# Final residual and layer-norm pass: pair indices loaded two rounds ahead into halves of the index tiles, pair gathers paced directly by the vector engine, and the normalisation step reordered

A Trainium2 kernel in raw Bass, reviewed for correctness before it was run.

## The reference

~~~python
import numpy as np
import jax
import jax.numpy as jnp
def _softmax(x, axis=-1):
    return jax.nn.softmax(x, axis=axis)
def _gelu(x):
    return jax.nn.gelu(x, approximate=True)
def _silu(x):
    return jax.nn.silu(x)
def _sigmoid(x):
    return jax.nn.sigmoid(x)
def _layernorm(x, axis=-1, eps=1e-05):
    m = jnp.mean(x, axis=axis, keepdims=True)
    v = jnp.var(x, axis=axis, keepdims=True)
    return (x - m) / jnp.sqrt(v + eps)
def _scatter_add(tgt, idx, src, axis=0):
    return tgt.at[idx].add(src)
def _segment_sum(src, seg, n):
    return jax.ops.segment_sum(src, seg, n)
kernel_name = 'mk_gnn_resnorm_d1_gnn_r32_f652a3'
def setup_inputs(seed: int=0):
    np.random.seed(seed)
    _w = jnp.asarray
    def _rec_inputs():
        import jax
        import jax.numpy as jnp
        _gk = jax.random.key(seed)
        x = -0.0005121 + 1.001 * jax.random.normal(jax.random.fold_in(_gk, 1), (50000, 64), jnp.float32)
        src = jax.random.randint(jax.random.fold_in(_gk, 2), (50000,), 0, 50000, jnp.int32)
        dst = jnp.minimum((50000 * jax.random.uniform(jax.random.fold_in(_gk, 3), (50000,)) ** 2.0).astype(jnp.int32), 49999)
        _o = jnp.argsort(dst, stable=True)
        src = src[_o]
        dst = dst[_o]
        return (x, src, dst)
    x, src, dst = _rec_inputs()
    def _L0_gnn_setup():
        import jax, jax.numpy as jnp
        import numpy as np
        N = 50000
        E = 25000
        D = 64
        L = 3
        def _edge_conv(x, src, dst, w1, bb1, w2, bb2):
            xi = x[dst]
            xj = x[src]
            m = jnp.concatenate([xi, xj - xi], axis=-1)
            h = jax.nn.relu(m @ w1 + bb1) @ w2 + bb2
            agg = jax.ops.segment_sum(h, dst, num_segments=N)
            cnt = jax.ops.segment_sum(jnp.ones((dst.shape[0],), h.dtype), dst, num_segments=N)
            return agg / jnp.maximum(cnt, 1.0)[:, None]
        key = jax.random.key(seed)
        k_x, k_e, k_w1, k_w2 = jax.random.split(key, 4)
        s = 0.05
        x = jax.random.normal(k_x, (N, D), jnp.float32)
        edge_index = jax.random.randint(k_e, (2, E), 0, N)
        W1 = jax.random.normal(k_w1, (L, 2 * D, 4 * D), jnp.float32) * s
        b1 = jnp.zeros((L, 4 * D), jnp.float32)
        W2 = jax.random.normal(k_w2, (L, 4 * D, D), jnp.float32) * s
        b2 = jnp.zeros((L, D), jnp.float32)
        return {'x': x, 'edge_index': edge_index, 'W1': W1, 'b1': b1, 'W2': W2, 'b2': b2}
    _L0_gnn_all = _L0_gnn_setup()
    _L0_gnn_in = {k: v for k, v in _L0_gnn_all.items() if k in ('W1', 'b1', 'W2', 'b2')}
    del _L0_gnn_all
    return {'x': x, 'src': src, 'dst': dst, 'L0_gnn_W1': _L0_gnn_in['W1'], 'L0_gnn_b1': _L0_gnn_in['b1'], 'L0_gnn_W2': _L0_gnn_in['W2'], 'L0_gnn_b2': _L0_gnn_in['b2']}
def reference(x, src, dst, L0_gnn_W1, L0_gnn_b1, L0_gnn_W2, L0_gnn_b2):
    import jax
    import jax.numpy as jnp
    def _L0_gnn_ref(x, edge_index, W1, b1, W2, b2):
        import jax, jax.numpy as jnp
        import numpy as np
        N = 50000
        E = 25000
        D = 64
        L = 3
        def _edge_conv(x, src, dst, w1, bb1, w2, bb2):
            xi = x[dst]
            xj = x[src]
            m = jnp.concatenate([xi, xj - xi], axis=-1)
            h = jax.nn.relu(m @ w1 + bb1) @ w2 + bb2
            agg = jax.ops.segment_sum(h, dst, num_segments=N)
            cnt = jax.ops.segment_sum(jnp.ones((dst.shape[0],), h.dtype), dst, num_segments=N)
            return agg / jnp.maximum(cnt, 1.0)[:, None]
        src = edge_index[0]
        dst = edge_index[1]
        for l in range(L):
            x = _edge_conv(x, src, dst, W1[l], b1[l], W2[l], b2[l])
            if l < L - 1:
                x = jax.nn.relu(x)
        return x
    edge_index = jnp.stack([src, dst])
    x = _layernorm(x + _L0_gnn_ref(x, edge_index, L0_gnn_W1, L0_gnn_b1, L0_gnn_W2, L0_gnn_b2), axis=-1)
    return x
_drawn_inputs = setup_inputs
def setup_inputs(seed=0):
    import zlib
    import numpy as np
    out = dict(_drawn_inputs(seed))
    spreads = {'L0_gnn_b1': (0.0, 0.1), 'L0_gnn_b2': (0.0, 0.1)}
    factors = {'L0_gnn_W1': 2.722}
    for name, (base, spread) in spreads.items():
        noise = np.random.default_rng([zlib.crc32(name.encode()), seed]).standard_normal(out[name].shape)
        drawn = base * np.exp(spread * noise) if base else spread * noise
        out[name] = jnp.asarray(drawn.astype(out[name].dtype))
    for name, factor in factors.items():
        out[name] = (out[name] * factor).astype(out[name].dtype)
    return out
~~~

## The kernel before

This version passed the check below.

Parts that the change does not touch are left out, as marked.

~~~python
from contextlib import ExitStack
import concourse.bass as bass
from concourse import mybir
F32 = mybir.dt.float32
BF16 = mybir.dt.bfloat16
I32 = mybir.dt.int32
I16 = mybir.dt.int16
U8 = mybir.dt.uint8
ALU = mybir.AluOpType
ACT = mybir.ActivationFunctionType
AX = mybir.AxisListType
P = 128
N = 50000
E = 50000
D = 64
HID = 256
HH = HID // P
L = 3
T = 4
G = T * P
NG = -(-max(N, E) // G)
R = NG * G
ZERO_ROW = R
W = D + 2
PITCH = 2 * D + 2
COUNT = D
SLOTS = 4
STEPS = NG // SLOTS
EPS = 1e-5
XT_SLOTS = 7
XT_ROUNDS = NG // XT_SLOTS
CHUNK = R // XT_ROUNDS
OH = 8
OH_ROUNDS = NG * T // OH
def uses(k):
    return -(-(NG - k) // SLOTS)
def program(nc, x, src, dst, dst_next, dst_prev, dst_line, dst_line_back, w1, b1, w2, b2, out):
    ctx = ExitStack()
    with ctx:
        def sb(name, shape, dt=F32):
            return ctx.enter_context(nc.sbuf_tensor(name, shape, dt))
        def ps(name, shape):
            return ctx.enter_context(nc.psum_tensor(name, shape, F32))
        def sem(name):
            return ctx.enter_context(nc.semaphore(name))
        def sems(name, n):
            return [sem(f"{name}{k}") for k in range(n)]
        node_table = nc.dram_tensor("node_table", [R, W], F32).ap()
        xi_rows = nc.dram_tensor("xi_rows", [R, D], F32).ap()
        edge_rows = [nc.dram_tensor(f"edge_rows{l}", [R + 1, D if l < L - 1 else 2 * D], F32).ap() for l in range(L)]
        goes_on = nc.dram_tensor("goes_on", [2, R], U8).ap()
        def by_group(table):
            return table[0:R, :].rearrange("(g p t) d -> g p (t d)", p=P, t=T)
        ident = sb("ident", [P, P])
        before = sb("before", [P, NG])
# ... lines 56 to 104 left out
        inv = [sb(f"inv{k}", [P, 2, T]) for k in range(2)]
        total_of = [sb(f"total_of{k}", [P, T]) for k in range(SLOTS)]
        neg_mean = [sb(f"neg_mean{k}", [P, T]) for k in range(SLOTS)]
        var = [sb(f"var{k}", [P, 3, T]) for k in range(2)]
# ... lines 109 to 117 left out
        edges_in = sem("edges_in")
        weights_in = sem("weights_in")
        zero_row_in = sem("zero_row_in")
        constants = sem("constants")
        index_made = sem("index_made")
        parts_cut = sem("parts_cut")
        parts_made = sem("parts_made")
        weights_made = sem("weights_made")
        zeros_made = sem("zeros_made")
        onehot_made = sem("onehot_made")
        onehot_used = sem("onehot_used")
        counted = sem("counted")
        totals_made = sem("totals_made")
        prefixed = sem("prefixed")
        upto_step = sem("upto_step")
        facts_turned = sem("facts_turned")
        place_made = sem("place_made")
        facts_made = sem("facts_made")
        xt_loaded = sems("xt_loaded", XT_SLOTS)
        xt_filled = sem("xt_filled")
        xt_stored = sems("xt_stored", XT_SLOTS)
        line_in = sem("line_in")
        line_compared = sem("line_compared")
        line_stored = sem("line_stored")
        runs_in = sem("runs_in")
        run_end_made = sem("run_end_made")
        idx_loaded = sems("idx_loaded", SLOTS)
        gathered = sems("gathered", SLOTS)
        near_loaded = sems("near_loaded", SLOTS)
        xi_stored = sems("xi_stored", SLOTS)
        turned = sem("turned")
        places_kept = sem("places_kept")
        feat_copied = sem("feat_copied")
        feat_filled = sem("feat_filled")
        hidden_made = sem("hidden_made")
        hidden_kept = sem("hidden_kept")
        value_made = sem("value_made")
        value_kept = sem("value_kept")
        summed = sem("summed")
        half_back = sem("half_back")
        back = sem("back")
        inv_step = sem("inv_step")
        rows_made = sem("rows_made")
        made_stored = sems("made_stored", SLOTS)
        behind_row_in = sem("behind_row_in")
        carried = sem("carried")
        behind_made = sem("behind_made")
        first_made = sem("first_made")
        pairs_added = sem("pairs_added")
        centred = sem("centred")
        cen_made = sem("cen_made")
        squared = sem("squared")
        root_made = sem("root_made")
        inv_made = sem("inv_made")
        passed = {e.engine: sem(name) for name, e in
                  (("passed_pool", nc.gpsimd), ("passed_sp", nc.sync), ("passed_dve", nc.vector), ("passed_pe", nc.tensor))}
        block = ctx.enter_context(nc.Block())
        def wait(eng, semaphore, value):
            if not isinstance(value, int) or value > 0:
                eng.wait_ge(semaphore, value)
        def exists(n):
            return not isinstance(n, int) or 0 <= n < NG
        def over_groups(eng, step, lag=0, first=1):
            for i in range(first):
                for k in range(SLOTS):
                    step(i, k)
            with eng.Fori(first, STEPS) as i:
                for k in range(SLOTS):
                    step(i, k)
            for n in range(STEPS * SLOTS, NG + lag):
                step(n // SLOTS, n % SLOTS)
        def wait_alone(eng, semaphore, value):
            wait(eng, semaphore, value)
            if not isinstance(value, int):
                eng.sem_inc(passed[eng.engine], 1)
        def slot_of(k, lag):
            return (k - lag) % SLOTS
        def slot_uses(i, k, lag):
            return i if k >= lag else i - 1
        assert SLOTS == 4
        def place_of(l, n):
            return NG - 1 - n if l == 1 else n
        def cols(n):
            return bass.ds(n * T, T)
        def edge_range(l, n):
            return (same_run_back if l == 1 else same_run)[:, bass.ds(n * G, G)]
        def along(l, ap):
            return ap[:, ::-1] if l == 1 else ap
        @block.sync
        def _(sp):
            sp.dma_start(dst_i[:, :], dst).then_inc(dst_in, 16)
            for a, ap in enumerate((dst_line, dst_line_back)):
                sp.dma_start(line[:, a, :], bass.AP(ap.tensor, 0, [[G, NG], [1, G + 1]])).then_inc(line_in, 16)
            sp.wait_ge(index_made, 1)
            sp.wait_ge(edges_in, 48)
            def first(i, k):
                n = i * SLOTS + k
                if exists(n):
                    wait(sp, xi_stored[k], 16 * i)
                    sp.dma_start(idx[k][:, :], dst_row[:, cols(n)]).then_inc(idx_loaded[k], 16)
                if exists(n - 2):
                    s = slot_of(k, 2)
                    sp.wait_ge(gathered[s], 16 * T * (slot_uses(i, k, 2) + 1))
                    if isinstance(n, int) and n - 2 + SLOTS >= NG:
                        sp.dma_start(idx[s][:, :], src_i[:, cols(s)]).then_inc(idx_loaded[s], 16)
                    sp.dma_start(by_group(xi_rows)[bass.ds(n - 2, 1), :, :].rearrange("a p (t d) -> p (a t) d", t=T),
                                 rows[s][:, :, 0:D]).then_inc(xi_stored[s], 16)
            over_groups(sp, first, lag=2)
            for l in range(L):
                near = by_group(xi_rows if l == 0 else edge_rows[l - 1])
                index = (src_i, end_of, start_of)[l]
                def load_index(i, k):
                    sp.dma_start(idx[k][:, :], index[:, cols(place_of(l, i * SLOTS + k))]).then_inc(idx_loaded[k], 16)
                def load_near(i, k):
                    sp.dma_start(rows[k][:, :, 0:D],
                                 near[bass.ds(place_of(l, i * SLOTS + k), 1), :, :].rearrange("a p (t d) -> p (a t) d", t=T))\
                        .then_inc(near_loaded[k], 16)
                if l == 0:
                    for k in range(SLOTS):
                        sp.wait_ge(xi_stored[k], 16 * uses(k))
                else:
                    if l == 1:
                        sp.wait_ge(places_kept, NG)
                    sp.wait_ge(turned, l * NG)
                    for k in range(SLOTS):
                        load_index(0, k)
                    for k in range(SLOTS):
                        sp.wait_ge(made_stored[k], 16 * uses(k) * l)
                for k in range(SLOTS):
                    load_near(0, k)
                if l == 1:
                    sp.dma_start(same_run[COUNT:COUNT + 1, G:R + G], same_run[COUNT + 1:COUNT + 2, G:R + G])\
                        .then_inc(behind_row_in, 16)
                def load(i, k):
                    if isinstance(i, int) and i == 0:
                        return
                    n = i * SLOTS + k
                    wait_alone(sp, turned, l * NG + n - SLOTS + 1)
                    if l == 0:
                        wait_alone(sp, places_kept, n - SLOTS + 1)
                    load_index(i, k)
                    load_near(i, k)
                over_groups(sp, load)
            def load_pair(i, k):
                n = i * SLOTS + k
                if isinstance(i, int) and i == 0:
                    sp.wait_ge(turned, L * NG)
                wait(sp, pairs_added, 2 * (n - SLOTS + 1))
                sp.dma_start(idx[k][:, 0:2], pair_row[:, bass.ds(n * 2, 2)]).then_inc(idx_loaded[k], 16)
                sp.dma_start(flat[k][:, T * D:2 * T * D], by_group(x)[bass.ds(n, 1), :, :].rearrange("a p n -> p (a n)"))\
                    .then_inc(near_loaded[k], 16)
            sp.wait_ge(facts_made, 3)
            over_groups(sp, load_pair)
            for k in range(SLOTS):
                sp.wait_ge(made_stored[k], 16 * uses(k) * (L + 1))
        @block.gpsimd
        def _(pool):
            pool.memset(w2_sb[:, :, :, :], 0.0)
            pool.memset(ident[:, :], 0.0)
            pool.memset(before[:, :], 1.0)
            pool.memset(eps[:, :], EPS)
            pool.memset(zeros16[:, :], 0.0)
            pool.iota(iota_lo[:, :], [[1, G]], base=0, channel_multiplier=0, allow_small_or_imprecise_dtypes=True)
            pool.iota(iota_hi[:, :], [[1, NG]], base=0, channel_multiplier=0, allow_small_or_imprecise_dtypes=True)
            pool.drain().then_inc(constants, 1)
            pool.affine_select(out=ident[:, :], in_=ident[:, :], compare_op=ALU.not_equal, fill=1.0,
                               base=0, pattern=[[-1, P]], channel_multiplier=1).then_inc(constants, 1)
            pool.affine_select(out=before[:, :], in_=before[:, :], compare_op=ALU.is_gt, fill=0.0,
                               base=0, pattern=[[1, NG]], channel_multiplier=-1).then_inc(constants, 1)
            def gather(table, turn, tiles, ready, places):
                last_row = pool.to_reg(table.shape[0] - 1)
                def step(i, k):
                    if isinstance(i, int) and i == 0:
                        ready(k)
                    wait_alone(pool, idx_loaded[k], 16 * (turn * uses(k) + i + 1))
                    for t in range(tiles):
                        pool.indirect_dma_start(
                            out=places(k, t), out_offset=None, in_=table,
                            in_offset=bass.IndirectOffsetOnAxis(ap=idx[k][:, t:t + 1], axis=0),
                            bounds_check=last_row).then_inc(gathered[k], 16)
                over_groups(pool, step)
            def nothing(k):
                pass
            def nodes_ready(k):
                if k == 0:
                    for j in range(XT_SLOTS):
                        pool.wait_ge(xt_stored[j], 16 * XT_ROUNDS)
            def edges_ready(l):
                def ready(k):
                    if k == 0:
                        pool.wait_ge(zero_row_in, 16 * L)
                        for j in range(SLOTS):
                            pool.wait_ge(made_stored[j], 16 * uses(j) * (l + 1))
                return ready
            def near_half(k, t):
                return rows[k][:, t, 0:D]
            def far_half(k, t):
                return rows[k][:, t, D:2 * D]
            def far_half_and_places(k, t):
                return rows[k][:, t, D:D + W]
            def pair(k, a):
                return flat[k][:, a * 2 * D:(a + 1) * 2 * D]
            gather(x, 0, T, nothing, near_half)
            gather(node_table, 1, T, nodes_ready, far_half_and_places)
            gather(edge_rows[0], 2, T, edges_ready(0), far_half)
            gather(edge_rows[1], 3, T, edges_ready(1), far_half)
            gather(edge_rows[2], 4, T // 2, edges_ready(2), pair)
        @block.tensor
        def _(pe):
            pe.wait_ge(constants, 1)
            pe.matmul(count_ps, zeros16[:, 0:NG], zeros16[:, :], start=True, stop=False)
            with pe.Fori(0, OH_ROUNDS) as i:
                for h in range(2):
                    pe.wait_ge(onehot_made, i * 2 + h + 1)
                    for t in range(OH // 2):
                        last = pe.matmul(count_ps, oh_hi[:, h, t, :], oh_lo[:, h, t, :], start=False, stop=False)
                    last.then_inc(onehot_used, 1)
            pe.matmul(count_ps, zeros16[:, 0:NG], zeros16[:, :], start=False, stop=True).then_inc(counted, 1)
            pe.wait_ge(constants, 3)
            pe.wait_ge(totals_made, 1)
            pe.matmul(prefix_ps, before[0:NG, :], total[:, :], start=True, stop=True).then_inc(prefixed, 1)
            for a, steps in enumerate((4, 5, 11, 11)):
                pe.wait_ge(upto_step, steps)
                for t in range(T):
                    last = pe.transpose(facts_ps[a][:, t, :], facts[:, a, t:G:T], ident[0:NG, 0:NG])
                last.then_inc(facts_turned, 1)
            pe.wait_ge(weights_made, 2)
            pe.wait_ge(weights_in, 16 * (2 + L + 2))
            for l in range(L):
                at = l * NG
                def stages(i, k):
                    n = i * SLOTS + k
                    if exists(n):
                        pe.wait_ge(gathered[k], 16 * T * ((l + 1) * uses(k) + i + 1))
                        pe.wait_ge(near_loaded[k], 16 * (l * uses(k) + i + 1))
                        wait(pe, feat_copied, at + n - 1)
                        if l:
                            wait(pe, feat_filled, at - NG + n - 1)
                        for t in range(T):
                            last = pe.transpose(feat_ps[k % 2][:, t:G:T], rows[k][:, t, 0:2 * D], ident[:, :])
                        last.then_inc(turned, 1)
                    def first_half_back():
                        if l == L - 1 and exists(n - 4):
                            wait(pe, rows_made, at + n - 4)
                            wait_alone(pe, summed, at + n - 3)
                            for t in range(T):
                                last = pe.transpose(back_ps[:, t, 0:D], sums[k % 2][0:D, 1 + t:G + 1:T], ident[0:D, 0:D])
                            last.then_inc(half_back, 1)
                    draining = isinstance(n, int) and n > NG - 1
                    if not draining:
                        first_half_back()
                    if exists(n - 1):
                        b = (k - 1) % 2
                        pe.wait_ge(feat_copied, at + n)
                        if l:
                            pe.wait_ge(feat_filled, at - NG + n)
                        wait(pe, hidden_kept, 2 * (at + n - 2))
                        for h in range(HH):
                            pe.matmul(hidden_ps[b][:, h, :], w1_sb[:, l, h * P:(h + 1) * P], feat[b][:, :],
                                      start=True, stop=True).then_inc(hidden_made, 1)
                    def sums_back():
                        if l < L - 1 and exists(n - 3):
                            wait(pe, rows_made, at + n - 3)
                            pe.wait_ge(summed, at + n - 2)
                            for t in range(T):
# ... lines 383 to 391 left out
                    def second_product():
                        if exists(n - 2):
                            b = k % 2
                            width = D + 1 if l < L - 1 else D
                            pe.wait_ge(hidden_kept, 2 * (at + n - 1))
                            wait(pe, value_kept, at + n - 2)
                            for h in range(HH):
                                last = pe.matmul(value_ps[0:width, :], w2_sb[:, l, h, 0:width], hidden[b][:, h, :],
# ... lines 400 to 410 left out
        def _(act):
# ... lines 412 to 421 left out
            for l in range(L):
                act.dma_start(edge_rows[l][ZERO_ROW:ZERO_ROW + 1, :], zeros16[0:1, 0:2 * edge_rows[l].shape[1]].bitcast(F32))\
                    .then_inc(zero_row_in, 16)
            def table(i):
                for k in range(XT_SLOTS):
                    wait(act, xt_stored[k], 16 * i)
                    act.dma_start(xt[k][:, :, 0:D],
                                  by_group(x)[bass.ds(i * XT_SLOTS + k, 1), :, :].rearrange("a p (t d) -> p (a t) d", t=T))\
# ... lines 430 to 435 left out
                act.dma_start(same_run[0:D + 1, bass.ds(i * CHUNK, CHUNK)],
                              goes_on[0:1, bass.ds(i * CHUNK, CHUNK)].broadcast_to([D + 1, CHUNK])).then_inc(runs_in, 16)
                act.dma_start(same_run[D + 1:P, bass.ds(i * CHUNK + G, CHUNK)],
                              goes_on[0:1, bass.ds(i * CHUNK, CHUNK)].broadcast_to([P - D - 1, CHUNK])).then_inc(runs_in, 16)
                act.dma_start(same_run_back[:, bass.ds(i * CHUNK, CHUNK)],
                              goes_on[1:2, bass.ds(i * CHUNK, CHUNK)].broadcast_to([D + 1, CHUNK])).then_inc(runs_in, 16)
                if isinstance(i, int) and i == 0:
                    act.wait_ge(place_made, 2)
# ... lines 444 to 455 left out
            for l in range(L):
                at = l * NG
                def stages(i, k):
                    n = i * SLOTS + k
                    if exists(n):
                        wait(act, hidden_made, 2 * (at + n - 1))
                        act.wait_ge(turned, at + n + 1)
                        p0 = D if l else 0
                        act.activation(feat[k % 2][p0:P, :], feat_ps[k % 2][p0:P, :], ACT.Copy)\
                            .then_inc(feat_copied, 1)
                    if exists(n - 1):
                        b = (k - 1) % 2
                        wait(act, value_made, at + n - 2)
                        for h in range(HH):
                            act.wait_ge(hidden_made, 2 * (at + n - 1) + h + 1)
                            act.activation(hidden[b][:, h, :], hidden_ps[b][:, h, :], ACT.Relu,
                                           bias=b1_sb[:, l * HH + h:l * HH + h + 1]).then_inc(hidden_kept, 1)
                    def keep_value():
                        if exists(n - 2):
                            b = k % 2
                            width = D + 1 if l < L - 1 else D
                            wait(act, summed, at + n - 3)
                            act.wait_ge(value_made, at + n - 1)
                            act.activation(value[b][0:width, :], value_ps[0:width, :], ACT.Identity,
# ... lines 480 to 483 left out
                    if l == L - 1 and exists(n - 4):
                        wait(act, made_stored[k], 16 * (l * uses(k) + slot_uses(i, k, 4)))
                        act.wait_ge(back, at + n - 3)
                        act.activation(made[k][:, :], back_ps[:, :, :].rearrange("p t d -> p (t d)"), ACT.Copy)\
# ... lines 488 to 491 left out
                    if exists(n - lag):
                        s, width = slot_of(k, lag), edge_rows[l].shape[1]
                        act.wait_ge(rows_made, at + n - lag + 1)
                        act.dma_start(by_group(edge_rows[l])[bass.ds(place_of(l, n - lag), 1), :, :].rearrange("a p n -> p (a n)"),
                                      made[s][:, 0:T * width]).then_inc(made_stored[s], 16)
                over_groups(act, stages, lag=3 if l < L - 1 else 4)
            def norm(i, k):
                n = i * SLOTS + k
                if exists(n):
                    b = k % 2
                    wait(act, inv_made, n - 1)
                    act.wait_ge(centred, n + 1)
                    for t in range(T):
                        wait(act, squared, T * n + t)
                        act.activation(sq[:, :], res[k][:, t, :], ACT.Square, bias=neg_mean[k][:, t:t + 1],
                                       accum_out=var[b][:, 0, t:t + 1]).then_inc(squared, 1)
                    act.wait_ge(squared, T * (n + 1))
                    act.activation(var[b][:, 1, :], var[b][:, 0, :], ACT.Sqrt, bias=eps[:, :], scale=1.0 / D)\
# ... lines 510 to 517 left out
        def _(dve):
            dve.memset(b2_sb[D:D + 1, :], 1.0).then_inc(weights_made, 1)
            dve.wait_ge(dst_in, 16)
            dve.tensor_scalar(dst_row[:, :], dst_i[:, :], N - 1, None, ALU.min).then_inc(index_made, 1)
            dve.tensor_scalar(hi_i[:, :], dst_i[:, :], 9, None, ALU.logical_shift_right).then_inc(parts_cut, 1)
            dve.tensor_scalar(lo_i[:, :], dst_i[:, :], G - 1, None, ALU.bitwise_and).then_inc(parts_cut, 1)
            dve.wait_ge(parts_cut, 2)
            dve.tensor_copy(hi[:, :], hi_i[:, :]).then_inc(parts_made, 1)
# ... lines 526 to 535 left out
            def onehot(i):
                for h in range(2):
                    wait(dve, onehot_used, i * 2 + h - 1)
                    dve.tensor_tensor(oh_hi[:, h, :, :], iota_hi[:, :].unsqueeze(1).broadcast_to([P, q, NG]),
                                      hi[:, bass.ds(i * OH + h * q, q)].unsqueeze(2).broadcast_to([P, q, NG]),
# ... lines 541 to 552 left out
            dve.wait_ge(upto_step, 1)
            dve.tensor_scalar(upto[:, 1:G + 1], count_ps, upto[:, 0:1], None, ALU.add).then_inc(upto_step, 1)
            dve.wait_ge(upto_step, 2)
            dve.tensor_tensor(has[:, :], upto[:, 1:G + 1], upto[:, 0:G], ALU.is_gt).then_inc(upto_step, 1)
            dve.wait_ge(upto_step, 3)
            for a, (first, off) in enumerate(((1, -1.0), (0, 0.0))):
                dve.scalar_tensor_tensor(facts[:, a, :], upto[:, first:first + G], off - ZERO_ROW, has[:, :],
                                         ALU.add, ALU.mult).then_inc(upto_step, 1)
            for a in range(2):
                dve.wait_ge(facts_turned, a + 1)
                dve.tensor_scalar(place_t[:, a, :, :].rearrange("p h t -> p t h"), facts_ps[a], float(ZERO_ROW), None,
                                  ALU.add).then_inc(place_made, 1)
            dve.tensor_tensor(recip[:, :], upto[:, 1:G + 1], upto[:, 0:G], ALU.subtract).then_inc(upto_step, 1)
            dve.tensor_scalar(lone[:, :], has[:, 1:G:2], -1.0, 1.0, ALU.mult, ALU.add).then_inc(upto_step, 1)
            dve.wait_ge(upto_step, 7)
            dve.tensor_scalar(recip[:, :], recip[:, :], 1.0, None, ALU.max).then_inc(upto_step, 1)
            dve.tensor_tensor(facts[:, 3, 0:G:2], facts[:, 0, 0:G:2], lone[:, :], ALU.mult).then_inc(upto_step, 1)
            dve.wait_ge(upto_step, 9)
            dve.tensor_tensor(facts[:, 3, 0:G:2], facts[:, 3, 0:G:2], facts[:, 0, 1:G:2], ALU.add)
            dve.reciprocal(recip[:, :], recip[:, :]).then_inc(upto_step, 1)
            dve.wait_ge(upto_step, 10)
            dve.tensor_tensor(facts[:, 2, :], recip[:, :], has[:, :], ALU.mult).then_inc(facts_made, 1)
            dve.wait_ge(facts_made, 1)
            dve.tensor_tensor(facts[:, 3, 1:G:2], facts[:, 2, 0:G:2], has[:, 1:G:2], ALU.mult).then_inc(facts_made, 1)
            dve.wait_ge(facts_made, 2)
            dve.tensor_tensor(facts[:, 2, 0:G:2], facts[:, 2, 0:G:2], lone[:, :], ALU.mult).then_inc(upto_step, 1)
            dve.wait_ge(facts_turned, 4)
            dve.tensor_copy(own_scale.rearrange("p (h t) -> p t h", t=T), facts_ps[2])
            dve.tensor_copy(before_scale.rearrange("p (h t) -> p t h", t=2), facts_ps[3][:, 1:T:2, :])
            dve.tensor_scalar(pair_row.rearrange("p (h t) -> p t h", t=2), facts_ps[3][:, 0:T:2, :], float(ZERO_ROW), None,
                              ALU.add).then_inc(facts_made, 1)
            dve.wait_ge(weights_in, 16 * (2 + L + 2))
            dve.tensor_tensor(w1_sb[0:D, :, :], w1_sb[0:D, :, :], w1b_low[:, :, :], ALU.subtract).then_inc(weights_made, 1)
            dve.wait_ge(runs_in, 16 * 3 * XT_ROUNDS)
            dve.wait_ge(run_end_made, 2)
            for l in range(L):
                at = l * NG
                def stages(i, k):
                    n = i * SLOTS + k
                    if exists(n) and l == 0:
                        dve.wait_ge(gathered[k], 16 * T * (uses(k) + i + 1))
                        dve.tensor_copy(end_of[:, cols(n)], rows[k][:, :, 2 * D].bitcast(I32))
                        dve.tensor_copy(start_of[:, cols(n)], rows[k][:, :, 2 * D + 1].bitcast(I32)).then_inc(places_kept, 1)
                    if exists(n) and l:
                        wait(dve, hidden_made, 2 * (at + n - 1))
                        dve.wait_ge(turned, at + n + 1)
                        wait(dve, feat_filled, at - NG + n)
                        carry = 0.0 if isinstance(n, int) and n == 0 else along(l, feat[(k - 1) % 2][0:D, :])[:, G - 1:G]
                        dve.tensor_tensor_scan(along(l, feat[k % 2][0:D, :]), edge_range(l, n)[0:D, :],
                                               along(l, feat_ps[k % 2][0:D, :]), carry, ALU.mult, ALU.add)\
                            .then_inc(feat_filled, 1)
                    if l < L - 1 and exists(n - 3):
# ... lines 605 to 612 left out
                        dve.wait_ge(inv_step, 2 * (at + m) + 2)
                        wait(dve, made_stored[s], 16 * (l * uses(s) + slot_uses(i, k, 3)))
                        dve.scalar_tensor_tensor(made[s][:, 0:T * D].rearrange("p (t d) -> p t d", t=T), back_ps[:, :, 0:D], 0.0,
                                                 inv[b][:, 1, :].unsqueeze(2).broadcast_to([P, T, D]), ALU.max, ALU.mult)\
                            .then_inc(rows_made, 1)
                    m = n - 2
                    b = k % 2
                    start = isinstance(m, int) and m == 0
                    if l < L - 1 and exists(m):
                        wait(dve, back, at + m - 1)
                        dve.wait_ge(value_kept, at + m + 1)
                        wait(dve, summed, at + m)
                        carry = 0.0 if start else along(l, sums[1 - b][0:D + 1, 1:G + 1])[:, G - 1:G]
                        dve.tensor_tensor_scan(along(l, sums[b][0:D + 1, 1:G + 1]), edge_range(l, m)[0:D + 1, :],
                                               along(l, value[b][0:D + 1, :]), carry, ALU.mult, ALU.add).then_inc(summed, 1)
                    if l == L - 1 and (exists(m) or (isinstance(m, int) and m == NG)):
                        last = isinstance(m, int) and m == NG
                        p0, p1 = (D if last else 0), (D if start else P)
                        dve.wait_ge(back, at + m - 1)
                        if not last:
                            dve.wait_ge(value_kept, at + m + 1)
                        dve.wait_ge(summed, at + m)
                        if not start:
                            dve.wait_ge(behind_made, m)
                        dve.tensor_tensor_scan(sums[b][p0:p1, 1:G + 1], same_run[p0:p1, bass.ds(m * G, G)], value[b][p0:p1, :],
                                               0.0 if start else sums[1 - b][p0:p1, G:G + 1], ALU.mult, ALU.add)\
                            .then_inc(summed, 1)
                        if start:
                            dve.memset(sums[b][0:D, 0:1], 0.0).then_inc(carried, 1)
                            dve.memset(sums[b][D:P, G:G + 1], 0.0).then_inc(carried, 1)
                        elif not last:
                            dve.tensor_copy(sums[b][0:D, 0:1], sums[1 - b][0:D, G:G + 1]).then_inc(carried, 1)
                        if not last:
                            dve.wait_ge(summed, at + m + 1)
                            dve.wait_ge(carried, m + 2)
                            dve.scalar_tensor_tensor(value[1 - b][D:P, :], same_run[0:D, bass.ds(m * G, G)], 0.0,
                                                     sums[b][0:D, 0:G], ALU.is_equal, ALU.mult).then_inc(behind_made, 1)
                if l == L - 1:
                    dve.wait_ge(behind_row_in, 16)
                over_groups(dve, stages, lag=3, first=2 if l == 0 else 1)
            def norm(i, k):
                n = i * SLOTS + k
                if exists(n - 1):
                    s = slot_of(k, 1)
                    dve.wait_ge(centred, n)
                    dve.tensor_tensor(cen[s][:, :, :], res[s][:, :, :],
                                      neg_mean[s][:, :].unsqueeze(2).broadcast_to([P, T, D]), ALU.add).then_inc(cen_made, 1)
                if exists(n):
                    dve.wait_ge(gathered[k], 16 * T * (L + 1) * uses(k) + 16 * (T // 2) * (i + 1))
                    dve.wait_ge(near_loaded[k], 16 * (L * uses(k) + i + 1))
                    xs = [flat[k][:, (T + t) * D:(T + t + 1) * D] for t in range(T)]
                    own = [flat[k][:, (t // 2) * 2 * D:(t // 2) * 2 * D + D] for t in range(T)]
                    ahead = [flat[k][:, (t // 2) * 2 * D + D:(t // 2 + 1) * 2 * D] for t in range(T)]
                    for t in (0, 2, 1, 3):
                        dve.scalar_tensor_tensor(res[k][:, t, :], own[t], own_scale[:, bass.ds(n * T + t, 1)], xs[t],
                                                 ALU.mult, ALU.add, accum_out=total_of[k][:, t:t + 1] if t % 2 else None)\
                            .then_inc(first_made, 1)
                if exists(n - 2):
                    b, s = k % 2, slot_of(k, 2)
                    dve.wait_ge(root_made, n - 1)
                    dve.reciprocal(var[b][:, 2, :], var[b][:, 1, :]).then_inc(inv_made, 1)
                if exists(n):
                    dve.wait_ge(first_made, T * n + 2)
                    for t in (0, 2):
                        dve.scalar_tensor_tensor(res[k][:, t, :], ahead[t], before_scale[:, bass.ds(n * 2 + t // 2, 1)],
                                                 res[k][:, t, :], ALU.mult, ALU.add, accum_out=total_of[k][:, t:t + 1])\
                            .then_inc(pairs_added, 1)
                if exists(n - 2):
                    dve.wait_ge(inv_made, n - 1)
                    dve.wait_ge(cen_made, n - 1)
                    dve.wait_ge(made_stored[s], 16 * (L * uses(s) + slot_uses(i, k, 2)))
                    dve.tensor_tensor(made[s][:, 0:T * D].rearrange("p (t d) -> p t d", t=T), cen[s][:, :, :],
                                      var[b][:, 2, :].unsqueeze(2).broadcast_to([P, T, D]), ALU.mult).then_inc(rows_made, 1)
                if exists(n):
                    dve.wait_ge(pairs_added, 2 * n + 2)
                    dve.wait_ge(first_made, T * (n + 1))
                    dve.tensor_scalar(neg_mean[k][:, :], total_of[k][:, :], -1.0 / D, None, ALU.mult)\
                        .then_inc(centred, 1)
            over_groups(dve, norm, lag=2)
def kernel(x, src, dst, L0_gnn_W1, L0_gnn_b1, L0_gnn_W2, L0_gnn_b2):
    import numpy as np
    import concourse.bacc as bacc
    from concourse.bass_utils import run_bass_kernel_spmd
    def pad(a, rows, fill):
        a = np.asarray(a)
        whole = np.full((rows,) + a.shape[1:], fill, a.dtype)
        whole[:a.shape[0]] = a
        return whole
    def by_tile(a):
        return np.ascontiguousarray(a.reshape(NG, P, T).transpose(1, 0, 2).reshape(P, NG * T))
    line = np.concatenate([np.full(1, -1, np.int32), pad(dst, R, N), np.full(1, N + 1, np.int32)])
    arrays = {
# ... lines 705 to 717 left out
    args = [nc.dram_tensor(name, a.shape, mybir.dt.from_np(a.dtype), kind="ExternalInput").ap()
            for name, a in arrays.items()]
    out = nc.dram_tensor("out_dram", (R, D), F32, kind="ExternalOutput").ap()
# ... lines 721 to 724 left out
~~~

## The change

The last pass gathers, for each group of 512 nodes, two pairs of edge rows, and adds them to x before the layer norm. The change takes the index load out of the critical chain. Each four-column index tile is split into two halves, so indices are loaded eight groups ahead under their own semaphores, while the gather waits for the vector engine to release the row slot four groups back. The x rows keep their old distance by being loaded four steps later in the same loop. On the vector engine, the first product of a group is issued before the previous group's centring, so that the centring wait is covered by useful work.

~~~diff
--- before.py
+++ after.py
@@ -24,9 +24,8 @@
 W = D + 2
 PITCH = 2 * D + 2
 COUNT = D
 SLOTS = 4
-STEPS = NG // SLOTS
 EPS = 1e-5
 XT_SLOTS = 7
 XT_ROUNDS = NG // XT_SLOTS
 CHUNK = R // XT_ROUNDS
@@ -141,8 +140,9 @@
         line_stored = sem("line_stored")
         runs_in = sem("runs_in")
         run_end_made = sem("run_end_made")
         idx_loaded = sems("idx_loaded", SLOTS)
+        pairs_loaded = sems("pairs_loaded", 2 * SLOTS)
         gathered = sems("gathered", SLOTS)
         near_loaded = sems("near_loaded", SLOTS)
         xi_stored = sems("xi_stored", SLOTS)
         turned = sem("turned")
@@ -176,17 +176,17 @@
             if not isinstance(value, int) or value > 0:
                 eng.wait_ge(semaphore, value)
         def exists(n):
             return not isinstance(n, int) or 0 <= n < NG
-        def over_groups(eng, step, lag=0, first=1):
+        def over_groups(eng, step, lag=0, first=1, size=SLOTS):
             for i in range(first):
-                for k in range(SLOTS):
+                for k in range(size):
                     step(i, k)
-            with eng.Fori(first, STEPS) as i:
-                for k in range(SLOTS):
+            with eng.Fori(first, NG // size) as i:
+                for k in range(size):
                     step(i, k)
-            for n in range(STEPS * SLOTS, NG + lag):
-                step(n // SLOTS, n % SLOTS)
+            for n in range(NG // size * size, NG + lag):
+                step(n // size, n % size)
         def wait_alone(eng, semaphore, value):
             wait(eng, semaphore, value)
             if not isinstance(value, int):
                 eng.sem_inc(passed[eng.engine], 1)
@@ -258,17 +258,19 @@
                     load_index(i, k)
                     load_near(i, k)
                 over_groups(sp, load)
             def load_pair(i, k):
-                n = i * SLOTS + k
-                if isinstance(i, int) and i == 0:
-                    sp.wait_ge(turned, L * NG)
-                wait(sp, pairs_added, 2 * (n - SLOTS + 1))
-                sp.dma_start(idx[k][:, 0:2], pair_row[:, bass.ds(n * 2, 2)]).then_inc(idx_loaded[k], 16)
-                sp.dma_start(flat[k][:, T * D:2 * T * D], by_group(x)[bass.ds(n, 1), :, :].rearrange("a p n -> p (a n)"))\
-                    .then_inc(near_loaded[k], 16)
+                n = i * 2 * SLOTS + k
+                s, half = k % SLOTS, k // SLOTS
+                wait(sp, pairs_added, 2 * (n - 2 * SLOTS + 1))
+                if exists(n):
+                    sp.dma_start(idx[s][:, 2 * half:2 * half + 2], pair_row[:, bass.ds(n * 2, 2)]).then_inc(pairs_loaded[k], 16)
+                if exists(n - SLOTS):
+                    sp.dma_start(flat[s][:, T * D:2 * T * D], by_group(x)[bass.ds(n - SLOTS, 1), :, :].rearrange("a p n -> p (a n)"))\
+                        .then_inc(near_loaded[s], 16)
             sp.wait_ge(facts_made, 3)
-            over_groups(sp, load_pair)
+            sp.wait_ge(turned, L * NG)
+            over_groups(sp, load_pair, lag=SLOTS, size=2 * SLOTS)
             for k in range(SLOTS):
                 sp.wait_ge(made_stored[k], 16 * uses(k) * (L + 1))
         @block.gpsimd
         def _(pool):
@@ -283,20 +285,36 @@
             pool.affine_select(out=ident[:, :], in_=ident[:, :], compare_op=ALU.not_equal, fill=1.0,
                                base=0, pattern=[[-1, P]], channel_multiplier=1).then_inc(constants, 1)
             pool.affine_select(out=before[:, :], in_=before[:, :], compare_op=ALU.is_gt, fill=0.0,
                                base=0, pattern=[[1, NG]], channel_multiplier=-1).then_inc(constants, 1)
-            def gather(table, turn, tiles, ready, places):
+            def gather(table, turn, ready, places):
                 last_row = pool.to_reg(table.shape[0] - 1)
                 def step(i, k):
                     if isinstance(i, int) and i == 0:
                         ready(k)
                     wait_alone(pool, idx_loaded[k], 16 * (turn * uses(k) + i + 1))
-                    for t in range(tiles):
+                    for t in range(T):
                         pool.indirect_dma_start(
                             out=places(k, t), out_offset=None, in_=table,
                             in_offset=bass.IndirectOffsetOnAxis(ap=idx[k][:, t:t + 1], axis=0),
                             bounds_check=last_row).then_inc(gathered[k], 16)
                 over_groups(pool, step)
+            def gather_pairs(table):
+                last_row = pool.to_reg(table.shape[0] - 1)
+                def step(i, k):
+                    n = i * 2 * SLOTS + k
+                    s, half = k % SLOTS, k // SLOTS
+                    if isinstance(n, int) and n == 0:
+                        edges_ready(L - 1)(0)
+                    wait_alone(pool, pairs_loaded[k], 16 * (i + 1))
+                    if not isinstance(n, int) or n >= SLOTS:
+                        wait_alone(pool, pairs_added, 2 * (n - SLOTS + 1))
+                    for a in range(T // 2):
+                        pool.indirect_dma_start(
+                            out=flat[s][:, a * 2 * D:(a + 1) * 2 * D], out_offset=None, in_=table,
+                            in_offset=bass.IndirectOffsetOnAxis(ap=idx[s][:, 2 * half + a:2 * half + a + 1], axis=0),
+                            bounds_check=last_row).then_inc(gathered[s], 16)
+                over_groups(pool, step, size=2 * SLOTS)
             def nothing(k):
                 pass
             def nodes_ready(k):
                 if k == 0:
@@ -314,15 +332,13 @@
             def far_half(k, t):
                 return rows[k][:, t, D:2 * D]
             def far_half_and_places(k, t):
                 return rows[k][:, t, D:D + W]
-            def pair(k, a):
-                return flat[k][:, a * 2 * D:(a + 1) * 2 * D]
-            gather(x, 0, T, nothing, near_half)
-            gather(node_table, 1, T, nodes_ready, far_half_and_places)
-            gather(edge_rows[0], 2, T, edges_ready(0), far_half)
-            gather(edge_rows[1], 3, T, edges_ready(1), far_half)
-            gather(edge_rows[2], 4, T // 2, edges_ready(2), pair)
+            gather(x, 0, nothing, near_half)
+            gather(node_table, 1, nodes_ready, far_half_and_places)
+            gather(edge_rows[0], 2, edges_ready(0), far_half)
+            gather(edge_rows[1], 3, edges_ready(1), far_half)
+            gather_pairs(edge_rows[2])
         @block.tensor
         def _(pe):
             pe.wait_ge(constants, 1)
             pe.matmul(count_ps, zeros16[:, 0:NG], zeros16[:, :], start=True, stop=False)
@@ -651,23 +667,27 @@
                     dve.wait_ge(behind_row_in, 16)
                 over_groups(dve, stages, lag=3, first=2 if l == 0 else 1)
             def norm(i, k):
                 n = i * SLOTS + k
+                if exists(n):
+                    dve.wait_ge(gathered[k], 16 * T * (L + 1) * uses(k) + 16 * (T // 2) * (i + 1))
+                    dve.wait_ge(near_loaded[k], 16 * (L * uses(k) + i + 1))
+                    xs = [flat[k][:, (T + t) * D:(T + t + 1) * D] for t in range(T)]
+                    own = [flat[k][:, (t // 2) * 2 * D:(t // 2) * 2 * D + D] for t in range(T)]
+                    ahead = [flat[k][:, (t // 2) * 2 * D + D:(t // 2 + 1) * 2 * D] for t in range(T)]
+                    def own_part(t):
+                        dve.scalar_tensor_tensor(res[k][:, t, :], own[t], own_scale[:, bass.ds(n * T + t, 1)], xs[t],
+                                                 ALU.mult, ALU.add, accum_out=total_of[k][:, t:t + 1] if t % 2 else None)\
+                            .then_inc(first_made, 1)
+                    own_part(0)
                 if exists(n - 1):
                     s = slot_of(k, 1)
                     dve.wait_ge(centred, n)
                     dve.tensor_tensor(cen[s][:, :, :], res[s][:, :, :],
                                       neg_mean[s][:, :].unsqueeze(2).broadcast_to([P, T, D]), ALU.add).then_inc(cen_made, 1)
                 if exists(n):
-                    dve.wait_ge(gathered[k], 16 * T * (L + 1) * uses(k) + 16 * (T // 2) * (i + 1))
-                    dve.wait_ge(near_loaded[k], 16 * (L * uses(k) + i + 1))
-                    xs = [flat[k][:, (T + t) * D:(T + t + 1) * D] for t in range(T)]
-                    own = [flat[k][:, (t // 2) * 2 * D:(t // 2) * 2 * D + D] for t in range(T)]
-                    ahead = [flat[k][:, (t // 2) * 2 * D + D:(t // 2 + 1) * 2 * D] for t in range(T)]
-                    for t in (0, 2, 1, 3):
-                        dve.scalar_tensor_tensor(res[k][:, t, :], own[t], own_scale[:, bass.ds(n * T + t, 1)], xs[t],
-                                                 ALU.mult, ALU.add, accum_out=total_of[k][:, t:t + 1] if t % 2 else None)\
-                            .then_inc(first_made, 1)
+                    for t in (2, 1, 3):
+                        own_part(t)
                 if exists(n - 2):
                     b, s = k % 2, slot_of(k, 2)
                     dve.wait_ge(root_made, n - 1)
                     dve.reciprocal(var[b][:, 2, :], var[b][:, 1, :]).then_inc(inv_made, 1)
~~~

## The check

The check is the build for the chip, then a run in the instruction-level simulator with its race detector on. The run must end, and the outputs must be finite and agree with the reference within bounds. The ways it can end:

A. it passes
B. a data race: two accesses to the same memory (SBUF, PSUM or DRAM) that nothing orders, a PSUM bank conflict among them
C. a semaphore race: a wait that different increments can meet, or an increment or clear that is not ordered with a wait and can change what the wait sees
D. deadlock or hang: instructions wait on each other for ever, whether the build finds the cycle, the simulator stops, or the run times out
E. NaN or inf turns up in an output or on the way
F. wrong values: finite, but they differ from the reference by more than the check allows
G. a read of memory that was never written or still holds another tile's data, or an access out of bounds
H. the build refuses the kernel: no space, an operand or instruction that the hardware rules do not allow, or a check of the builder such as low-precision accumulation
I. the chip stops the program with an error

## The review, before the run

Constants: `NG` is 98, and `uses(k)` is 25, 25, 24, 24. With `size=8` the loops run n = 0..7 in Python, `Fori(1, 12)` for 8..95, then a tail. The tail is 96..97 for the Pool engine and 96..101 for SP (`lag=SLOTS`).

**Index halves.** SP writes `idx[s][:, 2 * half:2 * half + 2]` and the gathers read column `2 * half + a`. Group n shares its half with group n-8. SP first waits for `2 * (n - 2 * SLOTS + 1)` on `pairs_added`, so group n-8 has been added and its gathers have finished. The load for n+4 touches the other two columns, which are disjoint bytes. The last old readers were the `edge_rows[1]` gathers. The tensor engine waited for those before its transposes, and `sp.wait_ge(turned, L * NG)` now stands before the whole loop.

**Gathered half of `flat`.** Gather n overwrites what group n-4 read. The index wait no longer implies release, because it covers only n-8. The added `wait_alone(pool, pairs_added, 2 * (n - SLOTS + 1))` restores that edge for every n >= 4. Groups 0..3 need only `turned`, which reaches Pool through `pairs_loaded`, since those loads are issued after SP's wait.

**x half of `flat`.** At step n SP loads group m = n-4. The wait `2 * (n - 7)` equals `2 * (m - 3)`, so group m-4 is done, exactly the old distance. Slot `k % SLOTS` equals m % 4. `exists(n - SLOTS)` skips n = 0..3, and tail steps 98..101 load groups 94..97, so all 98 loads happen.

**Semaphore counts.**
- `pairs_loaded[k]` rises by 16 once per round. Pool waits for `16 * (i + 1)`, and the tail needs 13 rounds on k = 0 and 1, which SP supplies. The next increment follows `pairs_added` of the same group, so the earlier wait is already past.
- `gathered[s]` still gains 32 per group in slot order after four full turns. That matches `16 * T * (L + 1) * uses(k) + 16 * (T // 2) * (i + 1)`.
- `near_loaded[s]` has one increment per group, and the next waits for the group that consumed it.
- `idx_loaded` now ends after four turns; the gathers shown that wait on it use turns 0..3.
- The largest tail wait on `pairs_added` is 188 out of 196.
- Eight more semaphores bring the visible total to about 95, below the 256 on the core, of which some are reserved.

**Deadlock.** Norm m needs its gather (`pairs_added` through m-4, an index load needing m-8) and its x rows (m-4). All point backwards. Waiting on `gathered` before centring n-1 adds no cycle, because neither gathers nor loads wait for `cen_made`, `inv_made` or `made_stored` of this pass. `edges_ready(L - 1)(0)` asks for the same `16 * uses(j) * 3` as before.

**Vector engine order.** This place deserves the least trust: `own_part(0)` now writes `res[k][:, 0, :]` before step n's waits on `centred`, `root_made` and `cen_made`.
- The scalar engine's squares of group n-4 read that slot. Step n-1 already waited for `root_made` at n-2, covering groups through n-3.
- Centring of n-4 read it too. Step n-1 waited for `cen_made` at n-2, which also covers it.
- The centring of n-1 uses another slot.
- Product order stays 0, 2, 1, 3, so `first_made` at `T * n + 2` still means products 0 and 2.
- At n = 98 and 99 `exists(n)` is false, so `own_part` is neither defined nor called.

**Build and values.** `edges_ready` is defined before `gather_pairs` is called. `bass.ds(n - SLOTS, 1)` starts at 4 inside the Fori. `STEPS` has no visible use left; only elided lines could hold one. The arithmetic and its operands are unchanged, and no new uninitialised region is read.

Chances: A 0.93, B 0.025, C 0.01, D 0.01, E 0.003, F 0.007, G 0.005, H 0.008, I 0.002.

Forecast: A

## The result

The version passed the check.

## An earlier try

An earlier version of this change failed with a semaphore race:

~~~text
SemaphoreRace: Pool (I-987) waits for semaphore $139 idx_loaded0 >= 1616, which can be met by SP (I-481) (incremented it to 1616) and also by SP (I-485) (incremented it to 1632): on hardware the wait may pass after either.
~~~

From that version to this one:

~~~diff
--- before.py
+++ after.py
@@ -19,19 +19,18 @@
 T = 4
 G = T * P
 NG = -(-max(N, E) // G)
 R = NG * G
 ZERO_ROW = R
 W = D + 2
 PITCH = 2 * D + 2
 COUNT = D
 SLOTS = 4
-STEPS = NG // SLOTS
 EPS = 1e-5
 XT_SLOTS = 7
 XT_ROUNDS = NG // XT_SLOTS
 CHUNK = R // XT_ROUNDS
 OH = 8
 OH_ROUNDS = NG * T // OH
 def uses(k):
     return -(-(NG - k) // SLOTS)
 def program(nc, x, src, dst, dst_next, dst_prev, dst_line, dst_line_back, w1, b1, w2, b2, out):
@@ -136,18 +135,19 @@
         xt_loaded = sems("xt_loaded", XT_SLOTS)
         xt_filled = sem("xt_filled")
         xt_stored = sems("xt_stored", XT_SLOTS)
         line_in = sem("line_in")
         line_compared = sem("line_compared")
         line_stored = sem("line_stored")
         runs_in = sem("runs_in")
         run_end_made = sem("run_end_made")
         idx_loaded = sems("idx_loaded", SLOTS)
+        pairs_loaded = sems("pairs_loaded", 2 * SLOTS)
         gathered = sems("gathered", SLOTS)
         near_loaded = sems("near_loaded", SLOTS)
         xi_stored = sems("xi_stored", SLOTS)
         turned = sem("turned")
         places_kept = sem("places_kept")
         feat_copied = sem("feat_copied")
         feat_filled = sem("feat_filled")
         hidden_made = sem("hidden_made")
         hidden_kept = sem("hidden_kept")
@@ -257,19 +257,19 @@
                         wait_alone(sp, places_kept, n - SLOTS + 1)
                     load_index(i, k)
                     load_near(i, k)
                 over_groups(sp, load)
             def load_pair(i, k):
                 n = i * 2 * SLOTS + k
                 s, half = k % SLOTS, k // SLOTS
                 wait(sp, pairs_added, 2 * (n - 2 * SLOTS + 1))
                 if exists(n):
-                    sp.dma_start(idx[s][:, 2 * half:2 * half + 2], pair_row[:, bass.ds(n * 2, 2)]).then_inc(idx_loaded[s], 16)
+                    sp.dma_start(idx[s][:, 2 * half:2 * half + 2], pair_row[:, bass.ds(n * 2, 2)]).then_inc(pairs_loaded[k], 16)
                 if exists(n - SLOTS):
                     sp.dma_start(flat[s][:, T * D:2 * T * D], by_group(x)[bass.ds(n - SLOTS, 1), :, :].rearrange("a p n -> p (a n)"))\
                         .then_inc(near_loaded[s], 16)
             sp.wait_ge(facts_made, 3)
             sp.wait_ge(turned, L * NG)
             over_groups(sp, load_pair, lag=SLOTS, size=2 * SLOTS)
             for k in range(SLOTS):
                 sp.wait_ge(made_stored[k], 16 * uses(k) * (L + 1))
         @block.gpsimd
@@ -299,19 +299,19 @@
                             bounds_check=last_row).then_inc(gathered[k], 16)
                 over_groups(pool, step)
             def gather_pairs(table):
                 last_row = pool.to_reg(table.shape[0] - 1)
                 def step(i, k):
                     n = i * 2 * SLOTS + k
                     s, half = k % SLOTS, k // SLOTS
                     if isinstance(n, int) and n == 0:
                         edges_ready(L - 1)(0)
-                    wait_alone(pool, idx_loaded[s], 16 * ((L + 1) * uses(s) + i * 2 + half + 1))
+                    wait_alone(pool, pairs_loaded[k], 16 * (i + 1))
                     if not isinstance(n, int) or n >= SLOTS:
                         wait_alone(pool, pairs_added, 2 * (n - SLOTS + 1))
                     for a in range(T // 2):
                         pool.indirect_dma_start(
                             out=flat[s][:, a * 2 * D:(a + 1) * 2 * D], out_offset=None, in_=table,
                             in_offset=bass.IndirectOffsetOnAxis(ap=idx[s][:, 2 * half + a:2 * half + a + 1], axis=0),
                             bounds_check=last_row).then_inc(gathered[s], 16)
                 over_groups(pool, step, size=2 * SLOTS)
             def nothing(k):
~~~

## Which parts matter

Each of these was run through the same check:

- the change without its part at lines 655 to 669 (from `if exists(n - 1):`) of the kernel before: passed the check

## Why

**What the evidence decides.** The full change passed, and so did the change without its vector-engine part at lines 655 to 669. The earlier try failed on its index semaphore. In the shown diff from that try, the repair is confined to that semaphore: the declaration of `pairs_loaded`, the increment and the wait. The same diff also drops the `STEPS` constant, which has no visible use.

**Index semaphores.** In the earlier try the pair loads incremented `idx_loaded[s]`, and Pool waited for `16 * ((L + 1) * uses(s) + i * 2 + half + 1)`. For slot 0, i = 0, half = 0 that is 16 * (100 + 1) = 1616, the value in the report. SP issues the load of group 0 (to 1616). It also issues the load of group 4 on the same slot (to 1632).

Nothing separates the two loads. The only wait in `load_pair`, `wait(sp, pairs_added, 2 * (n - 2 * SLOTS + 1))`, has a negative value for n = 4, so none is emitted. In later trips it asks only for group n-8, so group n-4 may still have its index load unconsumed. The Trainium skill's page on DMA says a transfer raises its semaphore by separate engine completions, so two in flight can fill one count together.

Splitting the tile into halves kept the bytes apart, but one counter could not tell the halves apart.

The passing version uses `.then_inc(pairs_loaded[k], 16)` with eight semaphores. Groups n and n+8 are now the nearest to share one. The load for n+8 waits for `2 * (n + 1)` on `pairs_added`. That follows the vector engine's wait on `gathered` for group n, which follows Pool's wait on `pairs_loaded[k]`. The earlier wait has therefore passed before the next increment can begin.

**Gathered half of `flat`.** Group n overwrites the pair rows that group n-4 read. Before the change, the index load itself waited for n-4, so Pool's index wait carried the release. With indices eight groups ahead it does not. `wait_alone(pool, pairs_added, 2 * (n - SLOTS + 1))` restores it. Dropping this line should leave gather n unordered with the reads of n-4 (not run).

**x half of `flat`.** SP's wait covers n-8, but at step n it loads x for m = n-4, so `2 * (n - 7)` equals `2 * (m - 3)`: group m-4 is finished. Loading x for n at step n would leave the reads of n-4 uncovered (not run). `lag=SLOTS` supplies steps 98 to 101, which load x for groups 94 to 97. Without them the last four waits on `near_loaded` would not be met (not run).

**Start of the pass.** The four-column index tiles were last read by the gathers of `edge_rows[1]`. The tensor engine waits for those before its transposes, and `sp.wait_ge(turned, L * NG)` stands before all pair loads.

**Vector-engine order.** `own_part(0)` writes `res[k][:, 0, :]` earlier than before. Of its older readers, the squares and the centring of n-4 are covered by `root_made` and `cen_made` waits in earlier steps. Neither waits on what this step does later. The products still run 0, 2, 1, 3, so `first_made` at `T * n + 2` still means 0 and 2. The run without this part shows that the rest of the change does not depend on it.

**Not settled.** No run removes the new Pool wait or the x-row lag, so their necessity rests on reading. Nothing shown measures whether the pass got faster.

## On a chip

The pass shows neither whether speed was gained nor real DMA timing. That partial completions on a chip could fill a shared count is stated on the skill's DMA page, and by the code each `pairs_loaded` semaphore now has at most one unconsumed load. No chip run is shown.

## The review in hindsight

The forecast was right. The step that decided it was "The next increment follows `pairs_added` of the same group, so the earlier wait is already past". That is exactly the property the earlier try lacked: there, one semaphore per slot took the loads of n-4 and n, while SP before the load of n waited only for n-8.

The closing of the `flat` halves was also sound: the review saw that the index wait "no longer implies release" and found the line that restores the edge.

The review placed its doubt elsewhere than the fault in this change's history. It named the vector-engine order as deserving the least trust; its checks of that order held, since the full version passed, and the earlier failure lay in the index semaphore. It also gave C less chance than B, although raising the number of index loads in flight puts the counter at risk as well as the bytes.

## What to carry to other kernels

When a prefetch distance is doubled, recheck two things separately: the bytes each load overwrites and the semaphore it increments. Disjoint halves of a buffer do not protect a wait for one load if another load in flight raises the same counter; check whether the increments of a later load can meet a wait meant for an earlier one. Then list every edge the old, shorter wait also carried, such as the release of another buffer, and find the line that now carries it.
